# A change to a kernel

A Trainium2 kernel in Tile. Each change is traced through the code before it is run; then its result is given, and at the end why.

## The inputs

From the reference program:

~~~python
kernel_name = 'mk_seq_postln_d1_jaxref_r4_8a79c0'
~~~

The reference program's inputs, by name, type and shape:

~~~text
L0_attn_hidden_states: float32 [8, 1024, 256]
L0_attn_w_in: float32 [1024, 256]
L0_attn_w_conv: float32 [512, 1, 4]
L0_attn_w_xproj: float32 [96, 512]
L0_attn_w_dt: float32 [512, 64]
L0_attn_b_dt: float32 [512]
L0_attn_A_log: float32 [512, 16]
L0_attn_D: float32 [512]
L0_attn_w_out: float32 [256, 512]
L0_ffn_W_qkv: float32 [256, 768]
L0_ffn_b_qkv: float32 [768]
L0_ffn_W_gate: float32 [256, 8]
L0_ffn_b_gate: float32 [8]
L0_ffn_W_experts: float32 [8, 256, 256]
L0_ffn_b_experts: float32 [8, 256]
~~~

## The kernel

This version passes the check below.

~~~python
from contextlib import ExitStack
import concourse.bass as bass
import concourse.tile as tile
from concourse import mybir
from concourse._compat import with_exitstack
from concourse.masks import make_identity
F32 = mybir.dt.float32
F32R = mybir.dt.float32r
AF = mybir.ActivationFunctionType
ALU = mybir.AluOpType
AX = mybir.AxisListType
PSUM = bass.MemoryType.PSUM
DRAM = bass.MemoryType.DRAM
P = 128
H = 256
DIN = 512
NS = 16
R = 64
KC = 4
CH = DIN // P
HK = H // P
LT = 512
NH = 16
HD = 16
NE = 8
EPS = 1e-5
def step(gen):
    if gen is not None:
        next(gen, None)
def drain(gen):
    if gen is not None:
        for _ in gen:
            pass
@with_exitstack
def scan_layer(ctx, tc, ident, eps, x, w_in, w_conv, w_x, w_dt, b_dt, a_log, d_skip, w_out, sel, rep, x2):
    nc = tc.nc
    NB, L, _ = x.shape
    NSTEP = L // LT
    TT = LT // P
    NQD, ND = 4, 8
    wp = ctx.enter_context(tc.tile_pool(name="s_w", bufs=1))
    p1 = ctx.enter_context(tc.tile_pool(name="s_1", bufs=1))
    p2 = ctx.enter_context(tc.tile_pool(name="s_2", bufs=2))
    p3 = ctx.enter_context(tc.tile_pool(name="s_3", bufs=3))
    ps_y = ctx.enter_context(tc.tile_pool(name="s_psy", bufs=1, space=PSUM))
    ps_a = ctx.enter_context(tc.tile_pool(name="s_psa", bufs=2, space=PSUM))
    ps_b = ctx.enter_context(tc.tile_pool(name="s_psb", bufs=2, space=PSUM))
    ps_m = ctx.enter_context(tc.tile_pool(name="s_psm", bufs=3, space=PSUM))
    dp = ctx.enter_context(tc.tile_pool(name="s_dram", bufs=2, space=DRAM))
    def load_x(b, s):
        t = p2.tile([P, TT, H], F32, tag="x", name=f"x_{b}_{s}")
        nc.sync.dma_start(t, x[b, s * LT : (s + 1) * LT, :].rearrange("(t p) h -> p t h", p=P))
        return t
    steps = [(b, s) for b in range(NB) for s in range(NSTEP)]
    first_x = load_x(*steps[0])
    wi = wp.tile([P, HK, 2 * DIN], F32, name="wi")
    nc.sync.dma_start(wi, w_in.rearrange("(k p) d -> p k d", p=P))
    wc = wp.tile([P, CH, KC], F32, name="wc")
    nc.sync.dma_start(wc, w_conv.rearrange("(c p) k -> p c k", p=P))
    wx = wp.tile([P, CH, R + 48], F32, name="wx")
    nc.vector.memset(wx, 0.0)
    wxr = w_x.rearrange("(c p) r -> p c r", p=P)
    nc.sync.dma_start(wx[:, :, 0 : R + NS], wxr[:, :, 0 : R + NS])
    nc.sync.dma_start(wx[:, :, R + 32 : R + 48], wxr[:, :, R + NS : R + 2 * NS])
    wd = wp.tile([R, DIN], F32, name="wd")
    nc.sync.dma_start(wd, w_dt)
    bd = wp.tile([P, CH], F32, name="bd")
    nc.sync.dma_start(bd, b_dt)
    dd = wp.tile([P, CH], F32, name="dd")
    nc.sync.dma_start(dd, d_skip)
    am = wp.tile([P, CH, NQD, NQD], F32, name="am")
    nc.sync.dma_start(am.rearrange("p c r q -> p (c r q)"), a_log)
    wo = wp.tile([P, CH, H], F32, name="wo")
    nc.sync.dma_start(wo, w_out.rearrange("(c p) h -> p c h", p=P))
    sl = wp.tile([P, NQD, 32], F32, name="sl")
    nc.sync.dma_start(sl.rearrange("p r m -> p (r m)"), sel)
    rp = wp.tile([R + 48, P], F32, name="rp")
    nc.sync.dma_start(rp[R : R + NS, :], rep)
    nc.sync.dma_start(rp[R + 32 : R + 48, :], rep)
    amf = am.rearrange("p c r q -> p (c r q)")
    nc.scalar.activation(amf, amf, AF.Exp)
    nc.vector.tensor_scalar_mul(amf, amf, -1.0)
    dg = wp.tile([P, CH, P], F32, name="dg")
    dw = wp.tile([P, CH, KC, P], F32, name="dw")
    for c in range(CH):
        nc.vector.tensor_scalar_mul(dg[:, c, :], ident, dd[:, c : c + 1])
        for k in range(KC):
            nc.vector.tensor_scalar_mul(dw[:, c, k, :], ident, wc[:, c, k : k + 1])
    half = wp.tile([P, TT], F32, name="half")
    nc.gpsimd.memset(half, -0.5)
    state = wp.tile([P, CH, NQD, NQD], F32, name="state")
    prev = {}
    def prep(i, out):
        b, s = steps[i]
        xt = out["x"]
        n_ = f"{b}_{s}"
        xT = p1.tile([P, HK, LT], F32, tag="xT", name=f"xT_{n_}")
        for k in range(HK):
            pt = ps_m.tile([P, LT], F32, tag="mm", name=f"pt_{n_}_{k}")
            for t in range(TT):
                nc.tensor.transpose(pt[:, t * P : (t + 1) * P], xt[:, t, k * P : (k + 1) * P], ident)
            nc.scalar.copy(xT[:, k, :], pt)
        yield
        hs = p2.tile([P, CH, KC - 1 + LT], F32, tag="hs", name=f"hs_{n_}")
        if s == 0:
            nc.gpsimd.memset(hs[:, :, 0 : KC - 1], 0.0)
        else:
            nc.scalar.copy(hs[:, :, 0 : KC - 1], prev["hs"][:, :, LT:])
        prev["hs"] = hs
        for c in range(CH):
            ph = ps_m.tile([P, LT], F32, tag="mm", name=f"ph_{n_}_{c}")
            for k in range(HK):
                nc.tensor.matmul(
                    ph, wi[:, k, c * P : (c + 1) * P], xT[:, k, :], start=(k == 0), stop=(k == HK - 1)
                )
            nc.scalar.copy(hs[:, c, KC - 1 :], ph)
            yield
        u = p2.tile([P, CH, LT], F32, tag="u", name=f"u_{n_}")
        for c in range(CH):
            pc = ps_m.tile([P, LT], F32, tag="mm", name=f"pc_{n_}_{c}")
            for k in range(KC):
                nc.tensor.matmul(pc, dw[:, c, k, :], hs[:, c, k : k + LT], start=(k == 0), stop=(k == KC - 1))
            nc.scalar.activation(u[:, c, :], pc, AF.Silu)
        g = p2.tile([P, CH, LT], F32, tag="g", name=f"g_{n_}")
        for c in range(CH):
            pr = ps_m.tile([P, LT], F32, tag="mm", name=f"pr_{n_}_{c}")
            for k in range(HK):
                nc.tensor.matmul(
                    pr, wi[:, k, DIN + c * P : DIN + (c + 1) * P], xT[:, k, :], start=(k == 0), stop=(k == HK - 1)
                )
            nc.scalar.activation(g[:, c, :], pr, AF.Silu)
        out["u"], out["g"] = u, g
        yield
        px = ps_m.tile([P, LT], F32, tag="mm", name=f"px_{n_}")
        for c in range(CH):
            nc.tensor.matmul(px[: R + 48, :], wx[:, c, :], u[:, c, :], start=(c == 0), stop=(c == CH - 1))
        xd = p1.tile([R + 48, LT], F32, tag="xd", name=f"xd_{n_}")
        nc.scalar.copy(xd, px[: R + 48, :])
        yield
        pb = ps_b.tile([P, LT], F32, tag="pb", name=f"pb_{n_}")
        nc.tensor.matmul(pb, rp[R : R + NS, :], xd[R : R + NS, :], start=True, stop=True)
        bt = p2.tile([P, 1, LT], F32, tag="bt", name=f"bt_{n_}")
        nc.scalar.copy(bt[:, 0, :], pb)
        pq = ps_m.tile([P, LT], F32, tag="mm", name=f"pq_{n_}")
        nc.tensor.matmul(pq, rp[R + 32 : R + 48, :], xd[R + 32 : R + 48, :], start=True, stop=True)
        ct = p2.tile([P, 1, LT], F32, tag="ct", name=f"ct_{n_}")
        nc.scalar.copy(ct[:, 0, :], pq)
        out["pb"], out["bt"], out["ct"] = pb, bt, ct
        yield
        out["dl"] = []
        for c in range(CH):
            pd = ps_m.tile([P, LT], F32, tag="mm", name=f"pd_{n_}_{c}")
            nc.tensor.matmul(pd, wd[:, c * P : (c + 1) * P], xd[0:R, :], start=True, stop=True)
            du = p2.tile([P, 2, LT], F32, tag="du", name=f"du_{n_}_{c}")
            nc.scalar.activation(du[:, 0, :], pd, AF.Softplus, bias=bd[:, c : c + 1])
            nc.gpsimd.tensor_mul(du[:, 1, :], du[:, 0, :], u[:, c, :])
            dl = dp.tile([NQD * ND, NQD, 2, LT], F32, tag=f"dl{c}", name=f"dl_{n_}_{c}")
            for q in range(NQD):
                nc.sync.dma_start(dl[:, q], du[32 * q : 32 * q + 32])
            out["dl"].append(dl)
        yield
    def load_quad(i, cr, o):
        c, r = divmod(cr, NQD)
        b, s = steps[i]
        t = p3.tile([P, NQD, 2, LT], F32, tag="ex", name=f"ex_{b}_{s}_{c}_{r}")
        src = o["dl"][c][ND * r : ND * r + ND].rearrange("d q a t -> d (q a t)")
        nc.sync.dma_start(
            t.rearrange("p q a t -> p (q a t)"), src.unsqueeze(0).to_broadcast([NS, ND, NQD * 2 * LT])
        )
        return t
    QUADS = CH * NQD
    cur = {"x": first_x}
    drain(prep(0, cur))
    loaded = [load_quad(0, cr, cur) for cr in range(2)]
    for i, (b, s) in enumerate(steps):
        n_ = f"{b}_{s}"
        nxt, gen = {}, None
        if i + 1 < len(steps):
            nxt["x"] = load_x(*steps[i + 1])
            gen = prep(i + 1, nxt)
        u, g, ct, bt, pb = cur["u"], cur["g"], cur["ct"], cur["bt"], cur["pb"]
        yg = p1.tile([P, CH, LT], F32, tag="yg", name=f"yg_{n_}")
        for c in range(CH):
            y = ps_y.tile([P, LT], F32, tag="y", name=f"y_{n_}_{c}")
            nc.tensor.matmul(y, dg[:, c, :], u[:, c, :], start=True, stop=True)
            for r in range(NQD):
                cr = c * NQD + r
                ex = loaded.pop(0)
                db = p2.tile([P, NQD, LT], F32, tag="db", name=f"db_{n_}_{c}_{r}")
                half_q = [P, NQD // 2, LT]
                nc.vector.tensor_mul(db[:, 0:2, :], ex[:, 0:2, 1, :], pb.unsqueeze(1).to_broadcast(half_q))
                nc.gpsimd.tensor_mul(db[:, 2:4, :], ex[:, 2:4, 1, :], bt.to_broadcast(half_q))
                z = p2.tile([P, NQD, LT], F32, tag="z", name=f"z_{n_}_{c}_{r}")
                for q in range(NQD):
                    da = ps_a.tile([P, LT], F32, tag="da", name=f"da_{n_}_{c}_{r}_{q}")
                    nc.scalar.activation(da, ex[:, q, 0, :], AF.Exp, scale=am[:, c, r, q : q + 1])
                    nc.vector.tensor_tensor_scan(
                        z[:, q, :], da, db[:, q, :],
                        0.0 if s == 0 else state[:, c, r, q : q + 1], ALU.mult, ALU.add,
                    )
                if s + 1 < NSTEP:
                    nc.scalar.copy(state[:, c, r, :], z[:, :, LT - 1])
                for h in range(2):
                    hq = slice(2 * h, 2 * h + 2)
                    nc.gpsimd.tensor_mul(z[:, hq, :], z[:, hq, :], ct.to_broadcast(half_q))
                for q in range(NQD):
                    nc.tensor.matmul(
                        y[32 * q : 32 * q + 32, :], sl[:, r, :], z[:, q, :], start=False, stop=True,
                        skip_group_check=True,
                    )
                step(gen)
                if cr + 2 < QUADS:
                    loaded.append(load_quad(i, cr + 2, cur))
                elif i + 1 < len(steps):
                    drain(gen)
                    loaded.append(load_quad(i + 1, cr + 2 - QUADS, nxt))
            nc.vector.tensor_mul(yg[:, c, :], y, g[:, c, :])
        xt = cur["x"]
        mv = p2.tile([P, TT, 2], F32, tag="ln_mv", name=f"mv_s{n_}")
        pos = []
        for t2 in range(TT // 2):
            po = ps_m.tile([P, 2, H], F32, tag="mm", name=f"po_{n_}_{t2}")
            for j in range(2):
                t = 2 * t2 + j
                for c in range(CH):
                    nc.tensor.matmul(
                        po[:, j, :], yg[:, c, t * P : (t + 1) * P], wo[:, c, :],
                        start=(c == 0), stop=(c == CH - 1),
                    )
            nc.vector.tensor_add(po, po, xt[:, 2 * t2 : 2 * t2 + 2, :])
            for j in range(2):
                st = p2.tile([P, 6], F32, tag="ln_st", name=f"st_s{n_}_{t2}_{j}")
                nc.vector.bn_stats(st, po[:, j, :])
                nc.vector.bn_aggr(mv[:, 2 * t2 + j, :], st)
            pos.append(po)
        ve = p2.tile([P, TT], F32, tag="ln_ve", name=f"ve_s{n_}")
        nc.vector.tensor_scalar_add(ve, mv[:, :, 1], EPS)
        rs = p2.tile([P, TT], F32, tag="ln_rs", name=f"rs_s{n_}")
        nc.gpsimd.tensor_tensor(rs, ve, half, ALU.pow)
        xo = p1.tile([P, TT, H], F32, tag="xo", name=f"xo_{n_}")
        for t in range(TT):
            nc.vector.tensor_scalar(
                xo[:, t, :], pos[t // 2][:, t % 2, :], mv[:, t, 0:1], rs[:, t : t + 1], ALU.subtract, ALU.mult
            )
        nc.sync.dma_start(x2[b][s * LT : (s + 1) * LT, :].rearrange("(t p) h -> p t h", p=P), xo)
        cur = nxt
@with_exitstack
def attention_moe_layer(ctx, tc, ident, x2, w_qkv, b_qk, b_v, w_gate, b_gate, w_exp, b_exp, out):
    nc = tc.nc
    NB = len(x2)
    S = x2[0].shape[0]
    NT = S // P
    QB = 512
    NQ = S // QB
    TQ = QB // P
    NP = NH // 2
    HC = P // HD
    KS = 4 * HD
    RING = 4
    LEAD = 22
    VW = HD + 1
    wp = ctx.enter_context(tc.tile_pool(name="a_w", bufs=1))
    p1 = ctx.enter_context(tc.tile_pool(name="a_1", bufs=1))
    p2 = ctx.enter_context(tc.tile_pool(name="a_2", bufs=2))
    p3 = ctx.enter_context(tc.tile_pool(name="a_3", bufs=3))
    p5 = ctx.enter_context(tc.tile_pool(name="a_5", bufs=5))
    ps_s = ctx.enter_context(tc.tile_pool(name="a_pss", bufs=3, space=PSUM))
    ps_a = ctx.enter_context(tc.tile_pool(name="a_psa", bufs=1, space=PSUM))
    ps_m = ctx.enter_context(tc.tile_pool(name="a_psm", bufs=1, space=PSUM))
    dp = ctx.enter_context(tc.tile_pool(name="a_dram", bufs=2, space=DRAM))
    wr = wp.tile([P, HK, 3 * H], F32, name="wr")
    nc.sync.dma_start(wr, w_qkv.rearrange("(k p) f -> p k f", p=P))
    bqk = wp.tile([P, 2, H // P], F32, name="bqk")
    nc.sync.dma_start(bqk, b_qk)
    bv = wp.tile([P, H], F32, name="bv")
    nc.sync.dma_start(bv, b_v.partition_broadcast(P))
    wg = wp.tile([P, HK, NE], F32, name="wg")
    nc.sync.dma_start(wg, w_gate.rearrange("(k p) e -> p k e", p=P))
    bg = wp.tile([P, NE], F32, name="bg")
    nc.sync.dma_start(bg, b_gate.partition_broadcast(P))
    we = wp.tile([P, HK, NE, H], F32, name="we")
    for k in range(HK):
        nc.sync.dma_start(we[:, k], w_exp[:, k * P : (k + 1) * P, :].rearrange("e p f -> p e f"))
    be = wp.tile([NE, H], F32, name="be")
    nc.sync.dma_start(be, b_exp)
    lower = wp.tile([P, NE, NE], F32, name="lower")
    nc.gpsimd.memset(lower, 1.0)
    nc.gpsimd.affine_select(
        out=lower, in_=lower, compare_op=ALU.is_gt, fill=0.0, base=0,
        pattern=[[1, NE], [-1, NE]], channel_multiplier=0,
    )
    half = wp.tile([P, NT], F32, name="ahalf")
    nc.gpsimd.memset(half, -0.5)
    vaug = []
    for i in range(2):
        t = wp.tile([P, NT, NH * VW + 32 - VW], F32, name=f"vaug{i}")
        nc.gpsimd.memset(t, 1.0)
        vaug.append(t)
    qst, kst = [], []
    for i in range(RING):
        t = wp.tile([KS + 2, 2, S], F32R, name=f"qst{i}")
        qst.append(t)
        t = wp.tile([KS + 2, 2, S], F32R, name=f"kst{i}")
        nc.gpsimd.memset(t[KS : KS + 2].bitcast(F32), 1.0)
        kst.append(t)
    def prep(b, o):
        acc = p2.tile([P, NT, H], F32, tag="acc", name=f"acc_{b}")
        nc.sync.dma_start(acc, x2[b].rearrange("(t p) h -> p t h", p=P))
        o["acc"] = acc
        yield
        xT = p1.tile([P, HK, S], F32, tag="xT", name=f"axT_{b}")
        for k in range(HK):
            for q in range(NQ):
                pt = ps_m.tile([P, QB], F32, tag="mm", name=f"apt_{b}_{k}_{q}")
                for t in range(TQ):
                    nc.tensor.transpose(
                        pt[:, t * P : (t + 1) * P], acc[:, q * TQ + t, k * P : (k + 1) * P], ident
                    )
                nc.scalar.copy(xT[:, k, q * QB : (q + 1) * QB], pt)
                yield
        o["d"] = []
        for c in range(H // P):
            d = dp.tile([2, P, 2, 2, S], F32, tag=f"qk{c}", name=f"qk_{b}_{c}")
            o["d"].append(d)
            for a in range(2):
                for q in range(NQ):
                    pq = ps_m.tile([P, QB], F32, tag="mm", name=f"pq_{b}_{c}_{a}_{q}")
                    for k in range(HK):
                        nc.tensor.matmul(
                            pq, wr[:, k, a * H + c * P : a * H + (c + 1) * P], xT[:, k, q * QB : (q + 1) * QB],
                            start=(k == 0), stop=(k == HK - 1),
                        )
                    hl = p3.tile([P, 2, QB], F32R, tag="hl", name=f"hl_{b}_{c}_{a}_{q}")
                    nc.scalar.activation(hl[:, 0, :], pq, AF.Identity, bias=bqk[:, a, c : c + 1])
                    nc.vector.scalar_tensor_tensor(
                        hl[:, 1, :], pq, bqk[:, a, c : c + 1], hl[:, 0, :].bitcast(F32), ALU.add, ALU.subtract
                    )
                    for i in range(2):
                        dst = d[a, :, :, i, :] if a == 0 else d[a, :, i, :, :]
                        nc.sync.dma_start(dst[:, :, q * QB : (q + 1) * QB], hl.bitcast(F32))
                    yield
        va = vaug[b % 2]
        o["v"] = va
        for t2 in range(NT // 2):
            pv = ps_m.tile([P, 2, H], F32, tag="mm", name=f"pv_{b}_{t2}")
            for j in range(2):
                t = 2 * t2 + j
                for k in range(HK):
                    nc.tensor.matmul(
                        pv[:, j, :], xT[:, k, t * P : (t + 1) * P], wr[:, k, 2 * H :],
                        start=(k == 0), stop=(k == HK - 1),
                    )
            for j in range(2):
                nc.vector.tensor_add(
                    va[:, 2 * t2 + j, 0 : NH * VW].rearrange("p (h d) -> p h d", d=VW)[:, :, 0:HD],
                    pv[:, j, :].rearrange("p (h d) -> p h d", d=HD), bv.rearrange("p (h d) -> p h d", d=HD),
                )
            yield
        pg = ps_m.tile([P, NT, NE], F32, tag="mm", name=f"pg_{b}")
        for t in range(NT):
            for k in range(HK):
                nc.tensor.matmul(
                    pg[:, t, :], xT[:, k, t * P : (t + 1) * P], wg[:, k, :], start=(k == 0), stop=(k == HK - 1)
                )
        lg = p2.tile([P, NT, NE], F32, tag="lg", name=f"lg_{b}")
        nc.vector.tensor_add(lg, pg, bg.unsqueeze(1).to_broadcast([P, NT, NE]))
        yield
        mx = p2.tile([P, NT, 1], F32, tag="gmx", name=f"gmx_{b}")
        nc.vector.tensor_reduce(mx[:, :, 0], lg, AX.X, ALU.max)
        ex = p2.tile([P, NT, NE], F32, tag="gex", name=f"gex_{b}")
        nc.vector.tensor_sub(ex, lg, mx.to_broadcast([P, NT, NE]))
        nc.scalar.activation(ex, ex, AF.Exp)
        sm = p2.tile([P, NT, 1], F32, tag="gsm", name=f"gsm_{b}")
        nc.vector.tensor_reduce(sm[:, :, 0], ex, AX.X, ALU.add)
        nc.vector.reciprocal(sm, sm)
        nc.vector.tensor_mul(ex, ex, sm.to_broadcast([P, NT, NE]))
        full = [P, NT, NE, NE]
        other = lg.unsqueeze(2).to_broadcast(full)
        own = lg.unsqueeze(3).to_broadcast(full)
        gt = p1.tile(full, F32, tag="ggt", name=f"ggt_{b}")
        nc.vector.tensor_tensor(gt, other, own, ALU.is_gt)
        eq = p1.tile(full, F32, tag="geq", name=f"geq_{b}")
        nc.vector.tensor_tensor(eq, other, own, ALU.is_equal)
        nc.gpsimd.tensor_mul(eq, eq, lower.unsqueeze(1).to_broadcast(full))
        nc.gpsimd.tensor_add(gt, gt, eq)
        rk = p2.tile([P, NT, NE], F32, tag="grk", name=f"grk_{b}")
        nc.vector.tensor_reduce(rk, gt, AX.X, ALU.add)
        cb = p2.tile([P, NT, NE], F32, tag="gcb", name=f"gcb_{b}")
        nc.vector.scalar_tensor_tensor(cb, rk, 1.5, ex, ALU.is_lt, ALU.mult)
        yield
        cT = p1.tile([NE, S], F32, tag="gcT", name=f"gcT_{b}")
        for q in range(NQ):
            pc = ps_m.tile([P, QB], F32, tag="mm", name=f"pc_{b}_{q}")
            for t in range(TQ):
                nc.tensor.matmul(
                    pc[:NE, t * P : (t + 1) * P], cb[:, q * TQ + t, :], ident, start=True, stop=True
                )
            nc.scalar.copy(cT[:, q * QB : (q + 1) * QB], pc[:NE, :])
            yield
        for t2 in range(NT // 2):
            pb = ps_m.tile([P, 2, H], F32, tag="mm", name=f"pb_{b}_{t2}")
            for j in range(2):
                t = 2 * t2 + j
                nc.tensor.matmul(pb[:, j, :], cT[:, t * P : (t + 1) * P], be, start=True, stop=True)
            nc.vector.tensor_add(acc[:, 2 * t2 : 2 * t2 + 2, :], pb, acc[:, 2 * t2 : 2 * t2 + 2, :])
            yield
        for t in range(NT):
            for e2 in range(NE // 2):
                pe = ps_m.tile([P, 2, H], F32, tag="mm", name=f"pe_{b}_{t}_{e2}")
                for k in range(HK):
                    nc.tensor.matmul(
                        pe.rearrange("p e f -> p (e f)"), xT[:, k, t * P : (t + 1) * P],
                        we[:, k, 2 * e2 : 2 * e2 + 2, :].rearrange("p e f -> p (e f)"),
                        start=(k == 0), stop=(k == HK - 1),
                    )
                for j in range(2):
                    e = 2 * e2 + j
                    nc.vector.scalar_tensor_tensor(
                        acc[:, t, :], pe[:, j, :], cb[:, t, e : e + 1], acc[:, t, :], ALU.mult, ALU.add
                    )
                yield
    pairs = [(b, p) for b in range(NB) for p in range(NP)]
    work = [{} for _ in range(NB)]
    def load_pair(i):
        b, p = pairs[i]
        for hh in range(2):
            h = 2 * p + hh
            c, r = divmod(h, HC)
            d = work[b]["d"][c]
            for a, t in ((0, qst[i % RING]), (1, kst[i % RING])):
                src = d[a, HD * r : HD * r + HD].rearrange("d i j s -> (d i j) s")
                nc.sync.dma_start(t[0:KS, hh, :].bitcast(F32), src)
    def maxima():
        for i, (b, p) in enumerate(pairs):
            qt_, kt_ = qst[i % RING], kst[i % RING]
            mn = p2.tile([P, 2 * NT], F32, tag="mn", name=f"mn_{b}_{p}")
            for hh in range(2):
                for t in range(NT):
                    s = ps_s.tile([P, S], F32, tag="s", name=f"sm_{b}_{p}_{hh}_{t}")
                    for kh in range(NQ):
                        cols = slice(kh * QB, (kh + 1) * QB)
                        nc.tensor.matmul(
                            s[:, cols], qt_[0:KS, hh, t * P : (t + 1) * P], kt_[0:KS, hh, cols],
                            start=True, stop=True,
                        )
                    m = hh * NT + t
                    nc.vector.tensor_reduce(mn[:, m : m + 1], s, AX.X, ALU.max, negate=True)
                    if m == 2 * NT - 1:
                        pt = ps_m.tile([P, P], F32, tag="mm", name=f"pm_{b}_{p}")
                        nc.tensor.transpose(pt[: 2 * NT, :], mn, ident)
                        mr = p2.tile([2 * NT, 2, P], F32R, tag="mr", name=f"mr_{b}_{p}")
                        nc.scalar.copy(mr[:, 0, :], pt[: 2 * NT, :])
                        nc.vector.tensor_sub(mr[:, 1, :], pt[: 2 * NT, :], mr[:, 0, :].bitcast(F32))
                        for g in range(2):
                            for l in range(2):
                                nc.sync.dma_start(
                                    qt_[KS + l : KS + l + 1, g, :].bitcast(F32),
                                    mr[g * NT : (g + 1) * NT, l, :].bitcast(F32),
                                )
                    yield
    def weigh(av, va, kt, p, es):
        for q in range(NQ):
            for hh in range(2):
                j = 2 * q + hh
                h = 2 * p + hh
                nc.tensor.matmul(
                    av[32 * j : 32 * j + 32, :], va[:, kt, VW * h : VW * h + 32], es[hh][:, q * QB : (q + 1) * QB],
                    start=(kt == 0), stop=(kt == NT - 1),
                )
    def weighted(i):
        b, p = pairs[i]
        qt_, kt_ = qst[i % RING], kst[i % RING]
        va, acc = work[b]["v"], work[b]["acc"]
        av = ps_a.tile([P, QB], F32, tag="av", name=f"av_{b}_{p}")
        waiting = []
        for kt in range(NT):
            es = []
            for hh in range(2):
                s = ps_s.tile([P, S], F32, tag="s", name=f"sc_{b}_{p}_{kt}_{hh}")
                for q in range(NQ):
                    cols = slice(q * QB, (q + 1) * QB)
                    nc.tensor.matmul(
                        s[:, cols], kt_[:, hh, kt * P : (kt + 1) * P], qt_[:, hh, cols], start=True, stop=True
                    )
                e = p5.tile([P, S], F32, tag="es", name=f"es_{b}_{p}_{kt}_{hh}")
                nc.scalar.activation(e, s, AF.Exp, scale=HD**-0.5)
                es.append(e)
                if hh == 0 and waiting:
                    weigh(av, va, *waiting.pop(0))
                if hh == 1:
                    waiting.append((kt, p, es))
                yield
        for w in waiting:
            weigh(av, va, *w)
        avs = p2.tile([P, QB], F32, tag="avs", name=f"avs_{b}_{p}")
        nc.scalar.copy(avs, av)
        pt = ps_m.tile([P, TQ, NQ, 2, 32], F32, tag="mm", name=f"pa_{b}_{p}")
        for t in range(TQ):
            nc.tensor.transpose(
                pt[:, t].rearrange("p q h s -> p (q h s)"), avs[:, t * P : (t + 1) * P], ident
            )
        rc = p2.tile([P, TQ, NQ, 2, 1], F32, tag="rc", name=f"rc_{b}_{p}")
        nc.vector.reciprocal(rc, pt[:, :, :, :, HD : HD + 1])
        ot = p2.tile([P, NQ, TQ, 2, HD], F32, tag="ot", name=f"ot_{b}_{p}")
        for q in range(NQ):
            nc.vector.tensor_mul(
                ot[:, q], pt[:, :, q, :, 0:HD], rc[:, :, q].to_broadcast([P, TQ, 2, HD])
            )
        dst = acc[:, :, 2 * HD * p : 2 * HD * (p + 1)]
        nc.gpsimd.tensor_add(dst, dst, ot.rearrange("p q t h d -> p (q t) (h d)"))
    drain(prep(0, work[0]))
    for i in range(RING):
        load_pair(i)
    mx = maxima()
    for _ in range(LEAD):
        step(mx)
    for i, (b, p) in enumerate(pairs):
        if p == 0:
            gen, tick = (prep(b + 1, work[b + 1]) if b + 1 < NB else None), 0
        if p == NP - RING and i + RING < len(pairs):
            assert len(work[b + 1]["d"]) == 2
        for _ in weighted(i):
            step(mx)
            tick += 4
            if tick >= 5:
                tick -= 5
                step(gen)
            if p == NP - 2 and gen is not None:
                step(gen)
        if i + RING < len(pairs):
            load_pair(i + RING)
        if p == NP - 2:
            drain(gen)
        if p < NP - 1:
            continue
        acc = work[b]["acc"]
        mv = p2.tile([P, NT, 2], F32, tag="ln_mv", name=f"mv_a{b}")
        for t in range(NT):
            st = p2.tile([P, 6], F32, tag="ln_st", name=f"st_a{b}_{t}")
            nc.vector.bn_stats(st, acc[:, t, :])
            nc.vector.bn_aggr(mv[:, t, :], st)
        ve = p2.tile([P, NT], F32, tag="ln_ve", name=f"ve_a{b}")
        nc.vector.tensor_scalar_add(ve, mv[:, :, 1], EPS)
        rs = p2.tile([P, NT], F32, tag="ln_rs", name=f"rs_a{b}")
        nc.gpsimd.tensor_tensor(rs, ve, half, ALU.pow)
        for t in range(NT):
            nc.vector.tensor_scalar(
                acc[:, t, :], acc[:, t, :], mv[:, t, 0:1], rs[:, t : t + 1], ALU.subtract, ALU.mult
            )
        nc.sync.dma_start(out[b].rearrange("(t p) h -> p t h", p=P), acc)
        work[b].clear()
@with_exitstack
def tile_kernel(
    ctx: ExitStack, tc, x, w_in, w_conv, w_x, w_dt, b_dt, a_log, d_skip, w_out, sel, rep,
    w_qkv, b_qk, b_v, w_gate, b_gate, w_exp, b_exp, out,
):
    nc = tc.nc
    cpool = ctx.enter_context(tc.tile_pool(name="const", bufs=1))
    dpool = ctx.enter_context(tc.tile_pool(name="x2", bufs=1, space=DRAM))
    ident = cpool.tile([P, P], F32, name="ident")
    make_identity(nc, ident)
    eps = cpool.tile([P, 1], F32, name="eps")
    nc.gpsimd.memset(eps, EPS)
    NB, L, _ = x.shape
    x2 = [dpool.tile([L, H], F32, tag=f"x2_{b}", name=f"x2_{b}") for b in range(NB)]
    scan_layer(tc, ident, eps, x, w_in, w_conv, w_x, w_dt, b_dt, a_log, d_skip, w_out, sel, rep, x2)
    attention_moe_layer(tc, ident, x2, w_qkv, b_qk, b_v, w_gate, b_gate, w_exp, b_exp, out)
def kernel(**inputs):
    import numpy as np
    import concourse.bacc as bacc
    from concourse.bass_utils import run_bass_kernel_spmd
    i = {k.removeprefix("L0_attn_").removeprefix("L0_ffn_"): np.asarray(v) for k, v in inputs.items()}
    b_qkv = i["b_qkv"]
    laid = {
        "x": i["hidden_states"],
        "w_in": i["w_in"].T,
        "w_conv": i["w_conv"].reshape(DIN, KC),
        "w_x": i["w_xproj"].T,
        "w_dt": i["w_dt"].T,
        "b_dt": i["b_dt"].reshape(CH, P).T,
        "a_log": i["A_log"].reshape(CH, 4, 4, 8, NS).transpose(4, 3, 0, 2, 1).reshape(P, CH * 16),
        "d_skip": i["D"].reshape(CH, P).T,
        "w_out": i["w_out"].T,
        "sel": np.tile(np.eye(8, dtype=np.float32)[:, None, None, :] * np.eye(4, dtype=np.float32)[None, :, :, None], (NS, 1, 1, 1)).reshape(P, 4 * 32),
        "rep": np.repeat(np.eye(NS, dtype=np.float32), 8, axis=1),
        "w_qkv": i["W_qkv"],
        "b_qk": b_qkv[: 2 * H].reshape(2, H // P, P).transpose(2, 0, 1),
        "b_v": b_qkv[2 * H :],
        "w_gate": i["W_gate"],
        "b_gate": i["b_gate"],
        "w_exp": i["W_experts"],
        "b_exp": i["b_experts"],
    }
    nc = bacc.Bacc("TRN2", target_bir_lowering=False, num_devices=1)
    arrays, args = {}, []
    for name, a in laid.items():
        a = np.ascontiguousarray(a)
        arrays[f"in_{name}"] = a
        args.append(nc.dram_tensor(f"in_{name}", a.shape, mybir.dt.from_np(a.dtype), kind="ExternalInput").ap())
    out = nc.dram_tensor("out_0", laid["x"].shape, F32, kind="ExternalOutput").ap()
    with tile.TileContext(nc) as tc:
        tile_kernel(tc, *args, out)
    r = run_bass_kernel_spmd(nc, [arrays], core_ids=[0])
    return r.results[0]["out_0"]
~~~

## The check

Each version is built for the chip and then run in the instruction-level simulator with its race detector on. The run must end, and the outputs must be finite and agree with the reference within bounds. A version can fail by a data race, a semaphore race, a deadlock, NaN or inf, wrong values, a read of memory that it has not written, or a refusal by the build. The simulator fills memory that was never written with NaN and refuses most reads of bytes that still belong to an earlier tile. Tile gives a tile its slot at its first write; tiles of one tag take their slots in the order in which the code first writes them, while other ready work may be reordered; a deadlock over slots is found when the kernel is built. The race detector takes semaphore waits and drains, with what follows from them, as order. Queue order serves between TensorE's matmuls and transposes, except in the row-tile case below; on another engine it does not order a compute instruction's write after an earlier compute instruction's read, whatever the distance. It also counts as data races, when nothing orders them, two engines on one PSUM bank and 32-partition quadrant, reads included; two matmuls from different row tiles of one tiling mode into one bank and quadrant; and two Pool instructions in which different Q7 cores both read or both write the same 16 partitions, the cores being counted from each operand's start partition. A wait on an engine's compute instruction covers its earlier compute instructions. Most reads of SBUF or PSUM bytes last written under another tensor's name are refused, padding included.

## Change 1, to the kernel above

~~~diff
--- before.py
+++ after.py
@@ -256,8 +256,9 @@
     NP = NH // 2
     HC = P // HD
     KS = 4 * HD
-    RING = 4
+    RING = 3
     LEAD = 22
+    TILES = 2 * NT
     VW = HD + 1
     wp = ctx.enter_context(tc.tile_pool(name="a_w", bufs=1))
     p1 = ctx.enter_context(tc.tile_pool(name="a_1", bufs=1))
@@ -296,10 +297,11 @@
         t = wp.tile([P, NT, NH * VW + 32 - VW], F32, name=f"vaug{i}")
         nc.gpsimd.memset(t, 1.0)
         vaug.append(t)
-    qst, kst = [], []
+    qmx, kmx, qst, kst = [], [], [], []
     for i in range(RING):
-        t = wp.tile([KS + 2, 2, S], F32R, name=f"qst{i}")
-        qst.append(t)
+        qmx.append(wp.tile([P, S], F32R, name=f"qmx{i}"))
+        kmx.append(wp.tile([P, S], F32R, name=f"kmx{i}"))
+        qst.append(wp.tile([KS + 2, 2, S], F32R, name=f"qst{i}"))
         t = wp.tile([KS + 2, 2, S], F32R, name=f"kst{i}")
         nc.gpsimd.memset(t[KS : KS + 2].bitcast(F32), 1.0)
         kst.append(t)
@@ -421,134 +423,153 @@
                 yield
     pairs = [(b, p) for b in range(NB) for p in range(NP)]
     work = [{} for _ in range(NB)]
+    def rows_of(i, a):
+        b, p = pairs[i]
+        c, r = divmod(2 * p, HC)
+        return work[b]["d"][c][a, HD * r : HD * r + 2 * HD].rearrange("d i j s -> (d i j) s")
+    def load_max(i):
+        if i < len(pairs):
+            for a, t in ((0, qmx[i % RING]), (1, kmx[i % RING])):
+                nc.sync.dma_start(t.bitcast(F32), rows_of(i, a))
     def load_pair(i):
-        b, p = pairs[i]
-        for hh in range(2):
-            h = 2 * p + hh
-            c, r = divmod(h, HC)
-            d = work[b]["d"][c]
+        if i < len(pairs):
             for a, t in ((0, qst[i % RING]), (1, kst[i % RING])):
-                src = d[a, HD * r : HD * r + HD].rearrange("d i j s -> (d i j) s")
-                nc.sync.dma_start(t[0:KS, hh, :].bitcast(F32), src)
+                for hh in range(2):
+                    nc.sync.dma_start(t[0:KS, hh, :].bitcast(F32), rows_of(i, a)[KS * hh : KS * hh + KS])
     def maxima():
         for i, (b, p) in enumerate(pairs):
-            qt_, kt_ = qst[i % RING], kst[i % RING]
-            mn = p2.tile([P, 2 * NT], F32, tag="mn", name=f"mn_{b}_{p}")
-            for hh in range(2):
-                for t in range(NT):
-                    s = ps_s.tile([P, S], F32, tag="s", name=f"sm_{b}_{p}_{hh}_{t}")
-                    for kh in range(NQ):
-                        cols = slice(kh * QB, (kh + 1) * QB)
+            qt_, kt_ = qmx[i % RING], kmx[i % RING]
+            mh = p2.tile([P, 2, NT, NQ], F32, tag="mh", name=f"mh_{b}_{p}")
+            for t in range(NT):
+                for kh in range(NQ):
+                    s = ps_s.tile([P, 2, QB], F32, tag="s", name=f"sm_{b}_{p}_{t}_{kh}")
+                    for hh in range(2):
+                        rows = slice(KS * hh, KS * hh + KS)
                         nc.tensor.matmul(
-                            s[:, cols], qt_[0:KS, hh, t * P : (t + 1) * P], kt_[0:KS, hh, cols],
+                            s[:, hh, :], qt_[rows, t * P : (t + 1) * P], kt_[rows, kh * QB : (kh + 1) * QB],
                             start=True, stop=True,
                         )
-                    m = hh * NT + t
-                    nc.vector.tensor_reduce(mn[:, m : m + 1], s, AX.X, ALU.max, negate=True)
-                    if m == 2 * NT - 1:
-                        pt = ps_m.tile([P, P], F32, tag="mm", name=f"pm_{b}_{p}")
-                        nc.tensor.transpose(pt[: 2 * NT, :], mn, ident)
-                        mr = p2.tile([2 * NT, 2, P], F32R, tag="mr", name=f"mr_{b}_{p}")
-                        nc.scalar.copy(mr[:, 0, :], pt[: 2 * NT, :])
-                        nc.vector.tensor_sub(mr[:, 1, :], pt[: 2 * NT, :], mr[:, 0, :].bitcast(F32))
-                        for g in range(2):
-                            for l in range(2):
-                                nc.sync.dma_start(
-                                    qt_[KS + l : KS + l + 1, g, :].bitcast(F32),
-                                    mr[g * NT : (g + 1) * NT, l, :].bitcast(F32),
-                                )
+                    nc.vector.tensor_reduce(mh[:, :, t, kh], s, AX.X, ALU.max)
                     yield
-    def weigh(av, va, kt, p, es):
+            mn = p2.tile([P, TILES], F32, tag="mn", name=f"mn_{b}_{p}")
+            nc.vector.tensor_reduce(mn.rearrange("p (h t) -> p h t", h=2), mh, AX.X, ALU.max, negate=True)
+            load_max(i + RING)
+            pt = ps_m.tile([P, P], F32, tag="mm", name=f"pm_{b}_{p}")
+            nc.tensor.transpose(pt[:TILES, :], mn, ident)
+            mr = p2.tile([TILES, 2, P], F32R, tag="mr", name=f"mr_{b}_{p}")
+            nc.scalar.copy(mr[:, 0, :], pt[:TILES, :])
+            nc.vector.tensor_sub(mr[:, 1, :], pt[:TILES, :], mr[:, 0, :].bitcast(F32))
+            for hh in range(2):
+                for l in range(2):
+                    nc.sync.dma_start(
+                        qst[i % RING][KS + l : KS + l + 1, hh, :].bitcast(F32),
+                        mr[hh * NT : (hh + 1) * NT, l, :].bitcast(F32),
+                    )
+    live = {}
+    def score(n):
+        i, m = divmod(n, TILES)
+        kt, hh = divmod(m, 2)
+        qt_, kt_ = qst[i % RING], kst[i % RING]
+        s = ps_s.tile([P, S], F32, tag="s", name=f"sc_{i}_{kt}_{hh}")
+        for q in range(NQ):
+            cols = slice(q * QB, (q + 1) * QB)
+            nc.tensor.matmul(s[:, cols], kt_[:, hh, kt * P : (kt + 1) * P], qt_[:, hh, cols], start=True, stop=True)
+        e = live[n] = p5.tile([P, S], F32, tag="es", name=f"es_{i}_{kt}_{hh}")
+        nc.scalar.activation(e, s, AF.Exp, scale=HD**-0.5)
+        if m == TILES - 1:
+            load_pair(i + RING)
+    def weigh(n):
+        i, m = divmod(n, TILES)
+        kt = m // 2
+        b, p = pairs[i]
+        va = work[b]["v"]
+        if kt == 0:
+            live["av"] = ps_a.tile([P, QB], F32, tag="av", name=f"av_{i}")
+        av = live["av"]
+        es = [live.pop(n), live.pop(n + 1)]
         for q in range(NQ):
             for hh in range(2):
-                j = 2 * q + hh
-                h = 2 * p + hh
+                j, h = 2 * q + hh, 2 * p + hh
                 nc.tensor.matmul(
-                    av[32 * j : 32 * j + 32, :], va[:, kt, VW * h : VW * h + 32], es[hh][:, q * QB : (q + 1) * QB],
-                    start=(kt == 0), stop=(kt == NT - 1),
+                    av[32 * j : 32 * j + 32, :], va[:, kt, VW * h : VW * h + 32],
+                    es[hh][:, q * QB : (q + 1) * QB], start=(kt == 0), stop=(kt == NT - 1),
                 )
-    def weighted(i):
+        if kt == NT - 1:
+            avs = live["avs"] = p2.tile([P, QB], F32, tag="avs", name=f"avs_{i}")
+            nc.scalar.copy(avs, av)
+    def collect(i):
         b, p = pairs[i]
-        qt_, kt_ = qst[i % RING], kst[i % RING]
-        va, acc = work[b]["v"], work[b]["acc"]
-        av = ps_a.tile([P, QB], F32, tag="av", name=f"av_{b}_{p}")
-        waiting = []
-        for kt in range(NT):
-            es = []
-            for hh in range(2):
-                s = ps_s.tile([P, S], F32, tag="s", name=f"sc_{b}_{p}_{kt}_{hh}")
-                for q in range(NQ):
-                    cols = slice(q * QB, (q + 1) * QB)
-                    nc.tensor.matmul(
-                        s[:, cols], kt_[:, hh, kt * P : (kt + 1) * P], qt_[:, hh, cols], start=True, stop=True
-                    )
-                e = p5.tile([P, S], F32, tag="es", name=f"es_{b}_{p}_{kt}_{hh}")
-                nc.scalar.activation(e, s, AF.Exp, scale=HD**-0.5)
-                es.append(e)
-                if hh == 0 and waiting:
-                    weigh(av, va, *waiting.pop(0))
-                if hh == 1:
-                    waiting.append((kt, p, es))
-                yield
-        for w in waiting:
-            weigh(av, va, *w)
-        avs = p2.tile([P, QB], F32, tag="avs", name=f"avs_{b}_{p}")
-        nc.scalar.copy(avs, av)
-        pt = ps_m.tile([P, TQ, NQ, 2, 32], F32, tag="mm", name=f"pa_{b}_{p}")
+        avs, acc = live.pop("avs"), work[b]["acc"]
+        pt = ps_m.tile([P, TQ, NQ, 2, 32], F32, tag="mm", name=f"pa_{i}")
         for t in range(TQ):
             nc.tensor.transpose(
                 pt[:, t].rearrange("p q h s -> p (q h s)"), avs[:, t * P : (t + 1) * P], ident
             )
-        rc = p2.tile([P, TQ, NQ, 2, 1], F32, tag="rc", name=f"rc_{b}_{p}")
+        rc = p2.tile([P, TQ, NQ, 2, 1], F32, tag="rc", name=f"rc_{i}")
         nc.vector.reciprocal(rc, pt[:, :, :, :, HD : HD + 1])
-        ot = p2.tile([P, NQ, TQ, 2, HD], F32, tag="ot", name=f"ot_{b}_{p}")
+        ot = p2.tile([P, NQ, TQ, 2, HD], F32, tag="ot", name=f"ot_{i}")
         for q in range(NQ):
             nc.vector.tensor_mul(
                 ot[:, q], pt[:, :, q, :, 0:HD], rc[:, :, q].to_broadcast([P, TQ, 2, HD])
             )
         dst = acc[:, :, 2 * HD * p : 2 * HD * (p + 1)]
         nc.gpsimd.tensor_add(dst, dst, ot.rearrange("p q t h d -> p (q t) (h d)"))
-    drain(prep(0, work[0]))
-    for i in range(RING):
-        load_pair(i)
-    mx = maxima()
-    for _ in range(LEAD):
-        step(mx)
-    for i, (b, p) in enumerate(pairs):
-        if p == 0:
-            gen, tick = (prep(b + 1, work[b + 1]) if b + 1 < NB else None), 0
-        if p == NP - RING and i + RING < len(pairs):
-            assert len(work[b + 1]["d"]) == 2
-        for _ in weighted(i):
-            step(mx)
-            tick += 4
-            if tick >= 5:
-                tick -= 5
-                step(gen)
-            if p == NP - 2 and gen is not None:
-                step(gen)
-        if i + RING < len(pairs):
-            load_pair(i + RING)
-        if p == NP - 2:
-            drain(gen)
-        if p < NP - 1:
-            continue
+    def normalize(b):
         acc = work[b]["acc"]
         mv = p2.tile([P, NT, 2], F32, tag="ln_mv", name=f"mv_a{b}")
         for t in range(NT):
             st = p2.tile([P, 6], F32, tag="ln_st", name=f"st_a{b}_{t}")
             nc.vector.bn_stats(st, acc[:, t, :])
             nc.vector.bn_aggr(mv[:, t, :], st)
+            if t % 2:
+                yield
         ve = p2.tile([P, NT], F32, tag="ln_ve", name=f"ve_a{b}")
         nc.vector.tensor_scalar_add(ve, mv[:, :, 1], EPS)
         rs = p2.tile([P, NT], F32, tag="ln_rs", name=f"rs_a{b}")
         nc.gpsimd.tensor_tensor(rs, ve, half, ALU.pow)
+        yield
+        yield
         for t in range(NT):
             nc.vector.tensor_scalar(
                 acc[:, t, :], acc[:, t, :], mv[:, t, 0:1], rs[:, t : t + 1], ALU.subtract, ALU.mult
             )
+            if t % 2:
+                yield
         nc.sync.dma_start(out[b].rearrange("(t p) h -> p t h", p=P), acc)
-        work[b].clear()
+    drain(prep(0, work[0]))
+    for i in range(RING):
+        load_max(i)
+        load_pair(i)
+    ALL = TILES * len(pairs)
+    PER = TILES * NP
+    eng = mybir.EngineType
+    with tc.manual_schedule(engines={eng.PE, eng.Activation, eng.DVE, eng.Pool}):
+        mx = maxima()
+        for _ in range(LEAD):
+            step(mx)
+        gens = []
+        for n in range(ALL + 7):
+            b, m = divmod(n, PER)
+            if m == 8 and b + 1 < NB:
+                gens.append(prep(b + 1, work[b + 1]))
+            if m == PER - LEAD - 2:
+                while gens:
+                    drain(gens.pop(0))
+            step(mx)
+            if n % 2 == 0 and 0 <= n - 4 < ALL:
+                weigh(n - 4)
+            if n < ALL:
+                score(n)
+            done = (n - 6) // TILES - 1
+            if (n - 6) % TILES == 0 and 0 <= done < len(pairs):
+                collect(done)
+                if done % NP == NP - 1:
+                    gens.insert(0, normalize(done // NP))
+            elif gens and m % 7 != 6:
+                if next(gens[0], gens) is gens:
+                    gens.pop(0)
+        while gens:
+            drain(gens.pop(0))
 @with_exitstack
 def tile_kernel(
     ctx: ExitStack, tc, x, w_in, w_conv, w_x, w_dt, b_dt, a_log, d_skip, w_out, sel, rep,
~~~

### Trace

1. Hunks in order.
 - Constants: RING goes from 4 to 3, and TILES = 2 * NT is new.
 - Tiles: `qmx{i}` and `kmx{i}` [128, S] F32R join `qst` and `kst`, three of each.
 - `rows_of`, `load_max` and `load_pair`: 128-row DRAM views and guarded loads.
 - `maxima`: matmuls on partitions 0-63 and 64-127 into `s[:, hh, :]`, new tag `mh`, and a tail that follows the last yield of each pair.
 - `weighted` becomes `score(n)`, `weigh(n)` and `collect(i)`, joined by the dict `live` (tags `es`, `av`, `avs`).
 - `normalize` is a generator, and `work[b].clear()` is gone.
 - The driver is one loop over n under `tc.manual_schedule` for four engines.

2. Sizes. Three `s` buffers of [P,S] next to two single banks, and `av` holding 2*NQ blocks of 32 partitions, give S = 1024, NT = 8, NQ = 2. Hence TILES = 16, NP = 8, PER = 128. PSUM: 3*2 + 1 + 1 = 8 banks, and `[P, 2, QB]` is the same two banks.

3. SBUF bytes per partition.
 - Rings: 3 * (2*8192 + 2*4096) = 73728, against 65536 before.
 - Other weights: wr 6144, we 16384, be 1024, bv 1024, two vaug 18368, small tiles 416, together 43360.
 - a_1: 8192 + 2048 + 2048 + 4096 = 16384.
 - a_2: 13792 * 2 = 27584.
 - a_3: 12288. a_5: 20480. const: 544.
 - Total: 194368. The Trainium skill's SBUF page gives about 208 KiB usable, 212992. It fits by about 18 KB.

4. Are the head rows right? `c, r = divmod(2 * p, HC)` with p = 5 gives c = 1, r = 2. The slice 32:64 of d flattens to 32*2*2 = 128 rows; the first 64 are head 10, the last 64 head 11. `load_pair` takes rows 64*hh to 64*hh+63, which are the rows the old code built from `HD * r` per head. The pair never crosses c, since 2p is even and HC = 8.

5. Do the two row tiles meet in one PSUM bank? `qt_[rows, ...]` with hh = 0 starts at partition 0, hh = 1 at 64, K = 64 each, so they may run at once. `s[:, hh, :]` is 512 fp32, one whole bank for each hh, so the two are in different banks. The next owner of a slot may be a K = 66 score matmul, or a maxima matmul. Before it comes `tensor_reduce(mh[:, :, t, kh], s, ...)`, which reads both banks and so waits for both matmuls; the new owner waits for that read. In the other direction the Exp read stands between. The start partitions 0 and 64 are legal row positions.

6. Maxima values. The reduce over X of [P,2,512] gives [P,2]. All 2*8*2 cells of `mh` are written over t and kh, and the second reduce gives `mn` at h*8+t, negated once. `mr[hh * NT : (hh + 1) * NT, l, :]` matches that order. No unwritten cell is read.

7. Does the tail come before its scores? Call j (from 0) of `maxima` makes tile j; the tail of pair i runs in call 16i+16. Loop trip n makes call 22+n, so that tail is at n = 16i-6. For pair 0 it is call 16, in the lead. Pair i's first score is at n = 16i. For the last pair it is likewise six trips early. Rows 64 and 65 of `qst[i % 3]` were last read by pair i-3 at n = 16i-33. No live row is overwritten in code order.

8. Ring reloads. `load_max(i + RING)` follows all matmuls of pair i on the same `qmx` slot. `load_pair(i + RING)` comes at m == 15 of `score`, after the last read. These are ordinary tile accesses, for which Tile makes the WAR and RAW waits; the manual block fixes order and does not stand for a critical section.

9. Is `work[b+1]["d"]` filled before `load_max` reads it? First need: i = 8b+5, n = 128b+74. `prep(b+1)` is appended at m = 8. Its q/k blocks for c = 0 end with call 1+4+4 = 9, for c = 1 with call 13. For b ≥ 1, `normalize(b-1)` stands in front with 10 yields, 11 calls. Chances from m = 7 to 73: 67, less 9 with m % 7 == 6, less collects at 22, 38, 54, 70, so 54. Needed: at most 24. The drain at m = 104 ends the rest before maxima of the new batch at m = 106. The removed assert guarded this, and the count closes it.

10. Can code order run out of slots, now that four engines keep it?
 - `es`, 5 slots: at even n, `weigh(n-4)` frees two before `score(n)`. Live are n-2, n-1, n, then n+1: four.
 - `mm`, 1 slot: every use in `prep`, the maxima tail and `collect` starts and ends between yields.
 - `av`, 1 slot: the copy at kt == 7 precedes the next kt == 0.
 - `avs`: written at n = 16i+18, popped at 16i+22, next write 16i+34.
 - `acc`, 2 slots: `acc_{b+1}` needs `acc_{b-1}` gone. Its `normalize` goes in at m = 6, ahead of prep in `gens`, so the output DMA is traced first.
 - `xT`, `ggt`, `gcT`: one prep at a time.
 - DRAM `qk{c}`: last reads of batch b-1 are at n = 128b-49, before m = 8.
 Code order is itself a feasible order.

11. `vaug[(b+1) % 2]` is last read for batch b-1 at n = 128b+2; prep rewrites it after m = 8. The ones column is untouched.

12. The end. `range(ALL + 7)` reaches ALL+6. The last `weigh` is at n = ALL+2 with argument ALL-2; the last `collect` at ALL+6 with done = len-1 inserts the last `normalize`, drained by the final `while`. At n = 6, done = -1 falls to the elif with empty `gens`. m never reaches 8 with b = NB. `next(gens[0], gens) is gens` pops only on exhaustion, since yields give None.

13. Does dropping `work[b].clear()` hold a slot? The language describes the release as depending on the accessors, not on a Python reference; `cur` and `prev` also kept references in the scan layer.

14. Weighing. The riskiest new access is the concurrent row-tile pair in `maxima`, closed by `s[:, hh, :]` being a bank per row tile. Next are the early `load_max` at m = 74, closed by the call count, and the fixed engine order over slots, closed by step 10. What remains is the builder's handling of `manual_schedule`, which no printed line shows. The forecast is that the version passes.

Verdict before the run: it passes the check (chance of passing: 84 in 100).

### Result

The version passed the check. It also gave the right result on a Trainium2 chip.

## Why change 1 passed

A near version deadlocked:

~~~text
DeadlockException: Deadlock detected!
Tile acc_2_11957 (needed by I-11958, InstDMACopy from kernel.py::310) is waiting for a slot of tag 'acc' of pool 'a_2' (bufs=2); all of that tag's slots are held by acc_0_9473, acc_1_9962.
If the tiles on a line above must be live at the same time, raise bufs= for their tag or give some of them another tag.
  line 622, in kernel: with tile.TileContext(nc) as tc:
~~~

From that version to this one:

~~~diff
--- before.py
+++ after.py
@@ -549,7 +549,7 @@
             step(mx)
         gens = []
-        for n in range(ALL + 6):
+        for n in range(ALL + 7):
             b, m = divmod(n, PER)
-            if m == 1 and b + 1 < NB:
+            if m == 8 and b + 1 < NB:
                 gens.append(prep(b + 1, work[b + 1]))
             if m == PER - LEAD - 2:
~~~

The place that could most easily have broken is the two-slot tag `acc` under the fixed engine order. `acc_{b+1}` takes the slot of `acc_{b-1}`, whose last users are `collect` of that batch's last pair, at m = 6, and `normalize(b-1)`, put in `gens` at m = 6. `if m == 8` appends `prep(b + 1, ...)` after that, and `gens.insert(0, normalize(...))` has put the normalize first. So its output DMA is traced before the load of `acc_{b+1}`.

The near version appended at m == 1, and `next(gens[0], gens)` ran in the same trip. The message shows I-11958, the DMA for `acc_2`, waiting while `acc_0` and `acc_1` hold both slots. The likely cycle is that prep's transposes of `acc_2` stand on TensorE, in code order, before the m = 6 `collect` transposes. The release of `acc_0` needs those, so each side waits for the other. The slots and the waiting load come from the message; the order comes from the code and `tc.manual_schedule`.

By the code, `range(ALL + 6)` would also have left out n = ALL+6, the last `collect` and the last `normalize`. That is not run, since the build stopped first. `range(ALL + 7)` reaches them.

The trace in hindsight. Step 10 decided it: `normalize` enters at m = 6, ahead of the prep appended at m = 8, so two `acc` slots suffice. Step 12 covers the other changed line, with the last `collect` at n = ALL+6. The recounts hold: 194368 bytes, 54 chances against 24 needed calls, and four live `es` tiles. The pass settles the doubt of step 14 over `manual_schedule` for this kernel, and step 13's point that dropping `work[b].clear()` holds no slot. Step 2 inferred S from the PSUM pools, not from a printed shape. The chip's right result is its own evidence.

To carry over. When generators are interleaved under a fixed engine order, find for each tag the trip of the old tile's last use and the trip of the new tile's first write, and check that the former is traced first. Check also that the loop's last trip still reaches the delayed stages.
